# Reordering of projection tiles, dequantisation lines and envelope steps inside each attention slot on the tensor, scalar and vector engines

A Trainium2 kernel in raw Bass, reviewed for correctness before it was run.

## The reference

~~~python
import numpy as np
import jax
import jax.numpy as jnp
def _softmax(x, axis=-1):
    return jax.nn.softmax(x, axis=axis)
def _gelu(x):
    return jax.nn.gelu(x, approximate=True)
def _silu(x):
    return jax.nn.silu(x)
def _sigmoid(x):
    return jax.nn.sigmoid(x)
def _layernorm(x, axis=-1, eps=1e-05):
    m = jnp.mean(x, axis=axis, keepdims=True)
    v = jnp.var(x, axis=axis, keepdims=True)
    return (x - m) / jnp.sqrt(v + eps)
def _scatter_add(tgt, idx, src, axis=0):
    return tgt.at[idx].add(src)
def _segment_sum(src, seg, n):
    return jax.ops.segment_sum(src, seg, n)
kernel_name = 'mk_flamingo_gated_d1_seqx_r8_60bf08'
def setup_inputs(seed: int=0):
    np.random.seed(seed)
    _w = jnp.asarray
    def _rec_inputs():
        import jax
        import jax.numpy as jnp
        _rk = jax.random.key(seed)
        x = 7.22e-05 + 1 * jax.random.normal(jax.random.fold_in(_rk, 1), (8, 128, 512), jnp.float32)
        _lenS = 128 - jax.random.randint(jax.random.fold_in(_rk, 7), (8,), 0, max(1, 128 // 4) + 1, jnp.int32)
        _lenS2 = 128 - jax.random.randint(jax.random.fold_in(_rk, 8), (8,), 0, max(1, 128 // 4) + 1, jnp.int32)
        _ctx_4096P = jax.random.normal(jax.random.fold_in(_rk, 11), (8, 16, 512), jnp.float32)
        _ctx_4096c = jax.random.dirichlet(jax.random.fold_in(_rk, 511), 0.3 * jnp.ones((16,), jnp.float32), (8, 128))
        _ctx_4096t = jnp.einsum('bsk,bkd->bsd', _ctx_4096c, _ctx_4096P)
        _ctx_4096t = _ctx_4096t * jax.lax.rsqrt(jnp.mean(jnp.square(_ctx_4096t)) + 1e-12) * 0.953939
        ctx_4096 = 4.13588e-05 + 0.999923 * (_ctx_4096t + 0.3 * jax.random.normal(jax.random.fold_in(_rk, 611), (8, 128, 512), jnp.float32))
        _g = jax.random.normal(jax.random.fold_in(_rk, 9001), (2, 1), jnp.float32)
        _g = jnp.sign(_g) * jnp.maximum(jnp.abs(_g), 1.0) + (_g == 0) * 1.0
        g_xattn = _g[0]
        g_ffn = _g[1]
        return (x, ctx_4096, g_xattn, g_ffn)
    x, ctx_4096, g_xattn, g_ffn = _rec_inputs()
    def _L0_xattn_setup():
        import jax, jax.numpy as jnp
        import numpy as np
        B, S, D = (1, 256, 512)
        H, HKV, DK, DV = (32, 8, 128, 128)
        key = jax.random.key(seed)
        ks = jax.random.split(key, 7)
        std = 0.02
        return {'q': jax.random.normal(ks[0], (B, S, D), jnp.float32), 'k': jax.random.normal(ks[1], (B, S, D), jnp.float32), 'v': jax.random.normal(ks[2], (B, S, D), jnp.float32), 'Wq': jax.random.normal(ks[3], (H * DK, D), jnp.float32) * std, 'Wk': jax.random.normal(ks[4], (HKV * DK, D), jnp.float32) * std, 'Wv': jax.random.normal(ks[5], (HKV * DV, D), jnp.float32) * std, 'Wd': jax.random.normal(ks[6], (D, H * DV), jnp.float32) * std}
    _L0_xattn_all = _L0_xattn_setup()
    _L0_xattn_in = {k: v for k, v in _L0_xattn_all.items() if k in ('Wq', 'Wk', 'Wv', 'Wd')}
    del _L0_xattn_all
    def _L0_ffn_setup():
        import jax, jax.numpy as jnp
        import numpy as np
        BLOCK = 64
        NF4_CODE = jnp.array([-1.0, -0.6961928009986877, -0.5250730514526367, -0.39491748809814453, -0.28444138169288635, -0.18477343022823334, -0.09105003625154495, 0.0, 0.07958029955625534, 0.16093020141124725, 0.24611230194568634, 0.33791524171829224, 0.44070982933044434, 0.5626170039176941, 0.7229568362236023, 1.0], dtype=jnp.float32)
        def dequant_nf4(q, absmax, shape):
            w = NF4_CODE[q.reshape(-1)]
            w = w.reshape(-1, BLOCK) * absmax[:, None]
            return w.reshape(shape)
        key = jax.random.key(seed)
        ks = jax.random.split(key, 7)
        HD, M = (512, 1792)
        nblk = HD * M // BLOCK
        x = jax.random.normal(ks[0], (2, 256, HD), dtype=jnp.float32)
        gate_q = jax.random.randint(ks[1], (M, HD), 0, 16, dtype=jnp.int32)
        up_q = jax.random.randint(ks[2], (M, HD), 0, 16, dtype=jnp.int32)
        down_q = jax.random.randint(ks[3], (HD, M), 0, 16, dtype=jnp.int32)
        gate_absmax = jax.random.uniform(ks[4], (nblk,), dtype=jnp.float32) * 0.05
        up_absmax = jax.random.uniform(ks[5], (nblk,), dtype=jnp.float32) * 0.05
        down_absmax = jax.random.uniform(ks[6], (nblk,), dtype=jnp.float32) * 0.05
        return {'x': x, 'gate_q': gate_q, 'gate_absmax': gate_absmax, 'up_q': up_q, 'up_absmax': up_absmax, 'down_q': down_q, 'down_absmax': down_absmax}
    _L0_ffn_all = _L0_ffn_setup()
    _L0_ffn_in = {k: v for k, v in _L0_ffn_all.items() if k in ('gate_q', 'gate_absmax', 'up_q', 'up_absmax', 'down_q', 'down_absmax')}
    del _L0_ffn_all
    return {'x': x, 'ctx_4096': ctx_4096, 'g_xattn': g_xattn, 'g_ffn': g_ffn, 'L0_xattn_Wq': _L0_xattn_in['Wq'], 'L0_xattn_Wk': _L0_xattn_in['Wk'], 'L0_xattn_Wv': _L0_xattn_in['Wv'], 'L0_xattn_Wd': _L0_xattn_in['Wd'], 'L0_ffn_gate_q': _L0_ffn_in['gate_q'], 'L0_ffn_gate_absmax': _L0_ffn_in['gate_absmax'], 'L0_ffn_up_q': _L0_ffn_in['up_q'], 'L0_ffn_up_absmax': _L0_ffn_in['up_absmax'], 'L0_ffn_down_q': _L0_ffn_in['down_q'], 'L0_ffn_down_absmax': _L0_ffn_in['down_absmax']}
def reference(x, ctx_4096, g_xattn, g_ffn, L0_xattn_Wq, L0_xattn_Wk, L0_xattn_Wv, L0_xattn_Wd, L0_ffn_gate_q, L0_ffn_gate_absmax, L0_ffn_up_q, L0_ffn_up_absmax, L0_ffn_down_q, L0_ffn_down_absmax):
    import jax
    import jax.numpy as jnp
    def _L0_xattn_ref(q, k, v, Wq, Wk, Wv, Wd):
        import jax, jax.numpy as jnp
        import numpy as np
        B, S, D = (1, 256, 512)
        H, HKV, DK, DV = (32, 8, 128, 128)
        b, s, _ = q.shape
        exp = H // HKV
        Q = (q @ Wq.T).reshape(b, s, HKV, exp, DK)
        K = (k @ Wk.T).reshape(b, s, HKV, DK)
        V = (v @ Wv.T).reshape(b, s, HKV, DV)
        scale = DK ** (-0.5)
        scores = jnp.einsum('bqhed,bkhd->bheqk', Q, K) * scale
        causal = jnp.tril(jnp.ones((s, s), dtype=bool))
        scores = jnp.where(causal, scores, jnp.finfo(scores.dtype).min)
        probs = jax.nn.softmax(scores, axis=-1)
        attn = jnp.einsum('bheqk,bkhd->bqhed', probs, V)
        attn = attn.reshape(b, s, H * DV)
        return attn @ Wd.T
    def _L0_ffn_ref(x, gate_q, gate_absmax, up_q, up_absmax, down_q, down_absmax):
        import jax, jax.numpy as jnp
        import numpy as np
        BLOCK = 64
        NF4_CODE = jnp.array([-1.0, -0.6961928009986877, -0.5250730514526367, -0.39491748809814453, -0.28444138169288635, -0.18477343022823334, -0.09105003625154495, 0.0, 0.07958029955625534, 0.16093020141124725, 0.24611230194568634, 0.33791524171829224, 0.44070982933044434, 0.5626170039176941, 0.7229568362236023, 1.0], dtype=jnp.float32)
        def dequant_nf4(q, absmax, shape):
            w = NF4_CODE[q.reshape(-1)]
            w = w.reshape(-1, BLOCK) * absmax[:, None]
            return w.reshape(shape)
        HD = x.shape[-1]
        M = gate_q.shape[0]
        Wg = dequant_nf4(gate_q, gate_absmax, (M, HD))
        Wu = dequant_nf4(up_q, up_absmax, (M, HD))
        Wd = dequant_nf4(down_q, down_absmax, (HD, M))
        g = jnp.einsum('bsh,mh->bsm', x, Wg)
        u = jnp.einsum('bsh,mh->bsm', x, Wu)
        h = jax.nn.silu(g) * u
        return jnp.einsum('bsm,hm->bsh', h, Wd)
    x = x + jnp.tanh(g_xattn[0]) * _L0_xattn_ref(_layernorm(x, axis=-1), ctx_4096, ctx_4096, L0_xattn_Wq, L0_xattn_Wk, L0_xattn_Wv, L0_xattn_Wd)
    x = x + jnp.tanh(g_ffn[0]) * _L0_ffn_ref(_layernorm(x, axis=-1), L0_ffn_gate_q, L0_ffn_gate_absmax, L0_ffn_up_q, L0_ffn_up_absmax, L0_ffn_down_q, L0_ffn_down_absmax)
    return x
_drawn_inputs = setup_inputs
def setup_inputs(seed=0):
    import zlib
    import numpy as np
    out = dict(_drawn_inputs(seed))
    spreads = {}
    factors = {'L0_xattn_Wq': 2.952,
     'L0_xattn_Wk': 2.941,
     'L0_ffn_gate_absmax': 3.266,
     'L0_ffn_up_absmax': 3.288,
     'L0_ffn_down_absmax': 3.299}
    for name, (base, spread) in spreads.items():
        noise = np.random.default_rng([zlib.crc32(name.encode()), seed]).standard_normal(out[name].shape)
        drawn = base * np.exp(spread * noise) if base else spread * noise
        out[name] = jnp.asarray(drawn.astype(out[name].dtype))
    for name, factor in factors.items():
        out[name] = (out[name] * factor).astype(out[name].dtype)
    return out
~~~

## The kernel before

This version passed the check below.

Parts that the change does not touch are left out, as marked.

~~~python
from contextlib import ExitStack
import concourse.bass as bass
from concourse import mybir
ALU = mybir.AluOpType
ACT = mybir.ActivationFunctionType
F32 = mybir.dt.float32
F32R = mybir.dt.float32r
I32 = mybir.dt.int32
AX_X = mybir.AxisListType.X
P = 128
B, S, D = 8, 128, 512
TOK = B * S
HALF = TOK // 2
KT = D // P
NG, NE = 8, 4
M = 1792
MT = M // P
SCALE = float(P) ** -0.5
EPS = 1e-5
MASKED = -3.0e38
W_QH = KT * 2 * P
W_K = KT * P
W_D = NE * D
W_G = 2 * W_QH + W_K + W_D
W_V = KT * 2 * P
PIECE_COLS = {"q0": (0, W_QH), "q1": (W_QH, W_QH), "k": (2 * W_QH, W_K), "d0": (W_G - W_D, W_D // 2), "d1": (W_G - W_D // 2, W_D // 2),
              "v0": (W_G, W_V // 2), "v1": (W_G + W_V // 2, W_V // 2)}
PIECE = W_QH
FF_J = 3 * D
FF = MT * FF_J
CHUNKS = NG * B
CH = FF // CHUNKS
TURN, TURNS = 2 * B, NG // 2
T_LAG, O_LAG, Y_LAG, TURN_LAG = 1, 2, 3, 5
LN_T = B
TILES = ((0, "q0", 1), (0, "k", 1), (1, "q1", 1), (1, "v", 2), (2, "q0", 2), (3, "q1", 2), (3, "v", 3), (4, "q0", 3),
# ... lines 37 to 39 left out
PROJ, PROJ_AHEAD = len(TILES), 5
FIRST_TILES = (20, 22, 19, 21, 23)
PIECES = ((2, "d0"), (2, "d1"), (3, "k"), (5, "q0"), (6, "q1"),
          (10, "d0"), (10, "d1"), (11, "k"), (12, "v0"), (12, "v1"), (13, "q0"), (14, "q1"))
PIECES_AHEAD = 5
FIRST_PIECES = (10, 11, 7, 8, 9)
PAIR = 2 * P
LINE = {
# ... lines 48 to 56 left out
ACT_LINES = ((8, 9), (14, 15), (0, 1), (10, 11))
POOL_LINES = ((2, 3), (4, 5), (12, 13))
def latest(things, slot, name, *more):
    found = [n for n, (at, *what) in enumerate(things) if what == [name, *more]]
    return max([n for n in found if things[n][0] < slot], default=found[-1] - len(things))
def slot_things(things, s, ahead, last):
    return tuple(n for n, thing in enumerate(things) if thing[0] == s and (n < len(things) - ahead or not last))
def slot_tiles(s, last):
    return slot_things(TILES, s, PROJ_AHEAD, last)
def slot_pieces(s, last):
    return slot_things(PIECES, s, PIECES_AHEAD, last)
def second_tile(turn, s, last):
    if s == 0:
        return () if isinstance(turn, int) and turn == 0 else tuple(n - PROJ for n in slot_tiles(TURN - 1, False)[1:])
    return slot_tiles(s - 1, last)[1:]
def wait_past(engine, semaphore, count):
    if not isinstance(count, int) or count > 0:
        engine.wait_ge(semaphore, count)
def flamingo(nc, x, ctx_t, gates, w_groups, w_v, ff_q, ff_absmax, out):
    ff_w = nc.dram_tensor("ff_dequantised", (P, FF), F32, kind="Internal").ap()
    with ExitStack() as stack:
        def sb(name, shape, dt=F32, on=None):
            return (on or stack).enter_context(nc.sbuf_tensor(name, shape, dt))
        def sem(name):
            return stack.enter_context(nc.semaphore(name))
        banks = [stack.enter_context(nc.psum_tensor(f"bank{i}", [P, D], F32)) for i in range(8)]
# ... lines 83 to 115 left out
        absmax = sb("absmax", [P, CH], F32, attn)
        q_c = [sb(f"q_c{i}", [P, CH], F32, attn) for i in range(2)]
        w_out = sb("w_out", [P, CH], F32, attn)
        with ExitStack() as first:
            ctx_raw = sb("ctx_raw", [P, KT, TOK], F32, first)
        line = [{k: sb(f"line{k[0]}_{i}", [P, CH], F32, attn) for k in LINE if k != (6, 7)} for i in range(2)]
        pt_hi = sb("pt_hi", [P, NE, P], F32R, attn)
        pt_lo = sb("pt_lo", [P, NE, P], F32R, attn)
# ... lines 124 to 148 left out
        ctx_hi_done, ctx_split = sem("ctx_hi_done"), sem("ctx_split")
        w_hi_done, w_split = sem("w_hi_done"), sem("w_split")
        proj_done, proj_hi, proj_split = sem("proj_done"), sem("proj_hi"), sem("proj_split")
        s_done, s_masked, max_done, bias_done = sem("s_done"), sem("s_masked"), sem("max_done"), sem("bias_done")
# ... lines 153 to 155 left out
        y_done, y_added = sem("y_done"), sem("y_added")
        qc_done, act_lines, pool_lines = sem("qc_done"), sem("act_lines"), sem("pool_lines")
        env_step, env_done, w_scaled = sem("env_step"), sem("env_done"), sem("w_scaled")
        gu_hi_done, gu_split = sem("gu_hi_done"), sem("gu_split")
        g_done, u_done, silu_done, h_done = sem("g_done"), sem("u_done"), sem("silu_done"), sem("h_done")
# ... lines 161 to 166 left out
        def flat4(tile):
            return tile[:, :, :, :].rearrange("p a k m -> p (a k m)")
        def h_cols(j, t=None):
            at, n = (j * TOK, TOK) if t is None else (j * TOK + t * HALF, HALF)
            return h[:, :, :].rearrange("p j t -> p (j t)")[:, bass.ds(at, n)]
        def wq(w, kt, e):
            at = e // 2 * W_QH + (kt * 2 + e % 2) * P
            return w[:, at:at + P]
        def wk(w, kt):
            return w[:, 2 * W_QH + kt * P:2 * W_QH + (kt + 1) * P]
        def wv(w, kt):
            return w[:, W_G + kt * PAIR:W_G + (kt + 1) * PAIR]
        def wd(w, e):
            at = W_G - W_D + e * D
            return w[:, at:at + D]
        def proj_dst(n, v, k, q):
            _, name, at = TILES[n]
            if name == "v":
                return v[:, at * 2:(at + 1) * 2, :, :].rearrange("p b g d -> p (b g d)")
            if name == "k":
                return k[:, at * HALF:(at + 1) * HALF]
            heads = int(name[1]) * 2
            return q[:, at % 2, heads:heads + 2, :].rearrange("p e t -> p (e t)")
        def made(turn, n):
            return turn * PROJ + (PROJ_AHEAD + n)
        def proj_bank(n):
            return proj_ps[(PROJ_AHEAD + n) % 2]
        def nproj(turn, n):
            return turn * PROJ + (PROJ_AHEAD + n + 1)
        def npiece(turn, p):
            return turn * len(PIECES) + (PIECES_AHEAD + p + 1)
        def piece(p, w):
            at, n = PIECE_COLS[PIECES[p][1]]
            return w[:, at:at + n]
        def piece_raw(p, i):
            return w_raw[i][:, 0:PIECE_COLS[PIECES[p][1]][1]]
        def before(turn, s, lag):
            n = turn * TURN + (s - lag)
            return (None if isinstance(n, int) and not 0 <= n < NG * B else n), (s - lag) % B
        def ln_bank(done, b):
            return (proj_ps if done else y_ps)[b % 2]
        def ln_stats(dve, done, b):
            if done:
                dve.wait_ge(y_added, (NG - 1) * B + b + 1)
            else:
                dve.wait_ge(x_in[b], 16)
            nc.vector.bn_stats(stats[:, b, :], xs[:, b, :]).then_inc(stats_done, 1)
            dve.wait_ge(stats_done, done + b + 1)
            nc.vector.bn_aggr(mv[:, b, :], stats[:, b, :]).then_inc(mv_done, 1)
            dve.wait_ge(mv_done, done + b + 1)
            nc.vector.tensor_scalar(eps_var[:, b:b + 1], mv[:, b, 1:2], EPS, None, ALU.add).then_inc(eps_done, 1)
        def ln_power(pool, done, b):
            pool.wait_ge(eps_done, done + b + 1)
            nc.gpsimd.tensor_tensor(rstd[:, b:b + 1], eps_var[:, b:b + 1], minus_half[:, b:b + 1], ALU.pow).then_inc(rstd_done, 1)
        def ln_norm(dve, done, b):
            dve.wait_ge(rstd_done, done + b + 1)
            wait_past(dve, ln_turned, done + b - 1)
            nc.vector.tensor_scalar(xn[b % 2][:, :], xs[:, b, :], mv[:, b, 0:1], rstd[:, b:b + 1],
                                    ALU.subtract, ALU.mult).then_inc(xn_done, 1)
        def ln_turn(pe, done, b):
            pe.wait_ge(xn_done, done + b + 1)
# ... lines 228 to 235 left out
        def ln_low(dve, done, b):
            dve.wait_ge(ln_hi_done, done + b + 1)
            at = slice(b * P, (b + 1) * P)
            nc.vector.tensor_tensor(ln_lo[:, :, at], ln_bank(done, b)[:, :].rearrange("p (k t) -> p k t", k=KT),
                                    f32(ln_hi[:, :, at]), ALU.subtract).then_inc(ln_split, 1)
        block = stack.enter_context(nc.Block())
        @block.sync
        def _(sp):
# ... lines 244 to 274 left out
            def load_dn(j, i, free):
                if free:
                    sp.wait_ge(dn_split, j - 1)
                sp.dma_start(dn_raw[i][:, :], ff_w[:, bass.ds(j * FF_J + 2 * D, D)]).then_inc(dn_in[i], 16)
            sp.wait_ge(proj_done, nproj(TURNS - 1, latest(TILES, TURN, "k", 1)))
            sp.wait_ge(w_stored, 16 * (CHUNKS - 3))
            for i in range(2):
# ... lines 282 to 300 left out
        def _(pool):
            def load_w(turn, p, i):
                slot, name = PIECES[p]
                if name[0] == "v":
                    half = int(name[1]) * (W_V // 2)
                    src = w_v[turn + 1, :, half:half + W_V // 2]
                else:
                    at, n = PIECE_COLS[name]
                    src = w_groups[turn * 2 + (slot // B + (name[0] != "d")), :, at:at + n]
                pool.dma_start(piece_raw(p, i), src).then_inc(w_in[i], 16)
            def low_w(turn, p):
                pool.wait_ge(w_hi_done, npiece(turn, p))
                nc.gpsimd.tensor_tensor(piece(p, w_lo), piece_raw(p, (PIECES_AHEAD + p) % 2), f32(piece(p, w_hi)),
                                        ALU.subtract).then_inc(w_split, 1)
            def next_w(turn, pieces, last):
                for p in pieces:
                    low_w(turn, p)
                for p in pieces:
                    if last and p + 2 >= len(PIECES) - PIECES_AHEAD:
                        continue
                    pool.wait_ge(w_split, npiece(turn, p))
                    load_w(turn + (p + 2) // len(PIECES), (p + 2) % len(PIECES), (PIECES_AHEAD + p) % 2)
            def norm(n, i):
                pool.wait_ge(rinv_done, n + 1)
                nc.gpsimd.tensor_tensor(prob[i][:, :, :], prob[i][:, :, :], rinv[i][:, :].unsqueeze(2).to_broadcast([P, NE, P]),
                                        ALU.mult).then_inc(norm_done, 1)
            def scale(c, i, ahead):
                pool.wait_ge(qc_done, c + (1 + ahead))
                pool.wait_ge(absmax_in, (c + 1) * 32)
                wait_past(pool, w_stored, c * 16)
                pool.wait_ge(env_done, c + 1)
                nc.gpsimd.tensor_tensor(w_out[:, :], line[i][8, 9][:, :], absmax[:, :], ALU.mult).then_inc(w_scaled, 1)
            def chunk(c, i):
                if isinstance(c, int) and c < 2:
                    pool.wait_ge(qc_done, c + 1)
                else:
                    scale(c - 2, i, 2)
                for key in POOL_LINES:
                    a, o = LINE[key]
                    nc.gpsimd.tensor_scalar(line[i][key][:, :], q_c[i][:, :], a, o, ALU.mult, ALU.add).then_inc(pool_lines, 1)
            def slot(turn, s, last):
                n, b = before(turn, s, 0)
                if s < TURN:
                    chunk(n, b % 2)
                    norm(n, b % 2)
                elif s < TURN + 2:
                    scale(turn * TURN + s - 2, b % 2, 0)
                next_w(turn, slot_pieces(s, last), last)
# ... lines 349 to 368 left out
            for b in range(3):
                ln_power(pool, 0, b)
            pool.wait_ge(w_split, 1)
            load_w(-1, FIRST_PIECES[2], 0)
            ln_power(pool, 0, 3)
            pool.wait_ge(w_split, 2)
            load_w(-1, FIRST_PIECES[3], 1)
            pool.wait_ge(w_split, 3)
            load_w(-1, FIRST_PIECES[4], 0)
            for k in range(0, KT, 2):
                pool.wait_ge(ctx_hi_done, k + 1)
                nc.gpsimd.tensor_tensor(ctx_lo[:, k, :], ctx_raw[:, k, :], f32(ctx_hi[:, k, :]), ALU.subtract).then_inc(ctx_split, 1)
            for b in range(4, B):
                ln_power(pool, 0, b)
            pool.wait_ge(w_split, 4)
            load_w(0, 0, 1)
            pool.wait_ge(w_split, 5)
            load_w(0, 1, 0)
            for s in range(TURN):
# ... lines 388 to 402 left out
        def _(act):
            def high_part(p, i):
                nc.scalar.activation(piece(p, w_hi), piece_raw(p, i), ACT.Copy).then_inc(w_hi_done, 1)
            def high_w(turn, p):
                slot, name = PIECES[p]
                nth = PIECES_AHEAD + p
                act.wait_ge(w_in[nth % 2], turn * (len(PIECES) // 2 * 16) + (nth // 2 + 1) * 16)
                if name[0] == "d":
                    wait_past(act, y_done, turn * TURN + slot // B * B)
                else:
                    user = ("v", 3) if name[0] == "v" else (name, 3 if name[0] == "q" else 1)
                    wait_past(act, proj_done, nproj(turn, latest(TILES, slot, *user)))
                high_part(p, nth % 2)
            def proj_high(done, n, bank):
                act.wait_ge(proj_done, done + 1)
                nc.scalar.activation(proj_dst(n, v_hi, k_hi, q_hi), bank[:, :], ACT.Copy).then_inc(proj_hi, 1)
            def exps(n, i):
                act.wait_ge(bias_done, n + 1)
                for e in range(NE):
                    ins = nc.scalar.activation(prob[i][:, e, :], prob[i][:, e, :], ACT.Exp, bias=bias[i][:, e:e + 1],
                                               scale=SCALE, accum_out=rsum[i][:, e:e + 1])
                ins.then_inc(exp_done, 1)
            def pt_high(n):
                act.wait_ge(t_done, n + 1)
                nc.scalar.activation(flat(pt_hi), t_ps[:, :], ACT.Copy).then_inc(pt_hi_done, 1)
            def ot_high(n):
                act.wait_ge(o_done, n + 1)
                nc.scalar.activation(flat(ot_hi), o_ps[:, :], ACT.Copy).then_inc(ot_hi_done, 1)
            def chunk(c, i):
                act.wait_ge(qc_done, c + 1)
                wait_past(act, w_scaled, c - 1)
                for key in ACT_LINES:
                    fn = ACT.Relu if key == (8, 9) else ACT.Identity
                    nc.scalar.activation(line[i][key][:, :], q_c[i][:, :], fn, bias=line_at[:, key[0]:key[0] + 1],
                                         scale=LINE[key][0]).then_inc(act_lines, 1)
            def slot(turn, s, last):
                for n in second_tile(turn, s, last):
                    proj_high(made(turn, n), n, proj_bank(n))
                if s < TURN:
                    n, b = before(turn, s, 0)
                    exps(n, b % 2)
                n, _ = before(turn, s, O_LAG)
                if n is not None:
                    ot_high(n)
                n, _ = before(turn, s, T_LAG)
                if n is not None:
                    pt_high(n)
                for p in slot_pieces(s, last):
                    high_w(turn, p)
                if s < TURN:
                    chunk(turn * TURN + s, s % 2)
                for n in slot_tiles(s, last)[:1]:
                    proj_high(made(turn, n), n, proj_bank(n))
                if last and s - TURN_LAG >= B:
                    ln_high(act, LN_T, s - TURN_LAG - B)
            def first_piece(i):
                act.wait_ge(w_in[i % 2], (i // 2 + 1) * 16)
                high_part(FIRST_PIECES[i], i % 2)
            def first_tile(i):
                proj_high(i, FIRST_TILES[i], proj_ps[i % 2])
            act.wait_ge(line_at_set, len(ACT_LINES))
            first_piece(0)
            for b in range(2):
                ln_high(act, 0, b)
            first_piece(1)
            for b in range(2, 4):
                ln_high(act, 0, b)
            first_piece(2)
            for k in range(KT):
                act.wait_ge(ctx_in[k], 16)
                nc.scalar.activation(ctx_hi[:, k, :], ctx_raw[:, k, :], ACT.Copy).then_inc(ctx_hi_done, 1)
                if k < 2:
                    first_tile(k)
            first_piece(3)
            first_piece(4)
            for i in range(2, PROJ_AHEAD):
                first_tile(i)
                for b in range(2 * i, min(2 * i + 2, B)):
                    ln_high(act, 0, b)
            act.wait_ge(gates_in, 16)
            nc.scalar.activation(gate[:, :], gate_raw[:, :], ACT.Tanh).then_inc(gate_done, 1)
            for s in range(TURN):
                slot(0, s, False)
            with act.Fori(1, TURNS - 1) as turn:
                for s in range(TURN):
                    slot(turn, s, False)
            def high_gu(j, i, pair):
                act.wait_ge(gu_in[i], (pair + 1) * 16)
                wait_past(act, u_done, 2 * (j - 1))
                nc.scalar.activation(flat4(gu_hi[i]), gu_raw[i][:, :], ACT.Copy).then_inc(gu_hi_done, 1)
            for s in range(TURN + TURN_LAG):
                slot(TURNS - 1, s, True)
                if TURN <= s < TURN + 2:
# ... lines 496 to 514 left out
                for i in range(2):
                    silus(jj * 2 + i, i)
            act.wait_ge(h_done, 2 * MT)
            for i in range(2):
                down_parts(0, i)
            with act.Fori(1, MT // 2) as jj:
                for i in range(2):
                    down_parts(jj, i)
        @block.vector
        def _(dve):
            def proj_low(done, n, bank):
                dve.wait_ge(proj_hi, done + 1)
                nc.vector.tensor_tensor(proj_dst(n, v_lo, k_lo, q_lo), bank[:, :],
                                        f32(proj_dst(n, v_hi, k_hi, q_hi)), ALU.subtract).then_inc(proj_split, 1)
            def softmax(n, i):
                dve.wait_ge(s_done, n + 1)
                nc.vector.tensor_tensor(prob[i][:, :, :], s_ps[i][:, :].rearrange("p (e k) -> p e k", e=NE),
                                        mask[:, :].unsqueeze(1).to_broadcast([P, NE, P]), ALU.add).then_inc(s_masked, 1)
                dve.wait_ge(s_masked, n + 1)
                nc.vector.tensor_reduce(bias[i][:, :], prob[i][:, :, :], AX_X, ALU.max).then_inc(max_done, 1)
                dve.wait_ge(max_done, n + 1)
                nc.vector.tensor_scalar(bias[i][:, :], bias[i][:, :], -SCALE, None, ALU.mult).then_inc(bias_done, 1)
            def rinvs(n, i):
                dve.wait_ge(exp_done, n + 1)
                nc.vector.reciprocal(rinv[i][:, :], rsum[i][:, :]).then_inc(rinv_done, 1)
            def pt_low(n):
                dve.wait_ge(pt_hi_done, n + 1)
                nc.vector.tensor_tensor(flat(pt_lo), t_ps[:, :], f32(flat(pt_hi)), ALU.subtract).then_inc(pt_split, 1)
            def ot_low(n):
                dve.wait_ge(ot_hi_done, n + 1)
                nc.vector.tensor_tensor(flat(ot_lo), o_ps[:, :], f32(flat(ot_hi)), ALU.subtract).then_inc(ot_split, 1)
            def add_y(n, b):
                dve.wait_ge(y_done, n + 1)
                nc.vector.scalar_tensor_tensor(xs[:, b, :], y_ps[b % 2][:, :], gate[:, 0:1], xs[:, b, :],
                                               ALU.mult, ALU.add).then_inc(y_added, 1)
            def codes(c, i):
                dve.wait_ge(q_in, (c + 1) * 16)
                nc.vector.tensor_scalar(q_c[i][:, :], q_raw[:, :], -7.0, None, ALU.add).then_inc(qc_done, 1)
            def envelope(c, i, steps):
                up, low = line[i][8, 9], line[i][0, 1]
                if steps == "first":
                    dve.wait_ge(act_lines, (c + 1) * 4)
                    nc.vector.tensor_tensor(up[:, :], up[:, :], line[i][14, 15][:, :], ALU.max).then_inc(env_step, 1)
                    dve.wait_ge(pool_lines, (c + 1) * 3)
                    nc.vector.tensor_tensor(low[:, :], low[:, :], line[i][2, 3][:, :], ALU.min).then_inc(env_step, 1)
                    return
                dve.wait_ge(env_step, c * 6 + 1)
                nc.vector.tensor_tensor(up[:, :], up[:, :], line[i][10, 11][:, :], ALU.max).then_inc(env_step, 1)
                dve.wait_ge(env_step, c * 6 + 2)
                nc.vector.tensor_tensor(low[:, :], low[:, :], line[i][4, 5][:, :], ALU.min).then_inc(env_step, 1)
                dve.wait_ge(env_step, c * 6 + 3)
                nc.vector.tensor_tensor(up[:, :], up[:, :], line[i][12, 13][:, :], ALU.max).then_inc(env_step, 1)
                dve.wait_ge(env_step, c * 6 + 4)
                nc.vector.scalar_tensor_tensor(low[:, :], q_c[i][:, :], LINE[6, 7][0], low[:, :],
                                               ALU.mult, ALU.min).then_inc(env_step, 1)
                dve.wait_ge(env_step, c * 6 + 6)
                nc.vector.scalar_tensor_tensor(up[:, :], low[:, :], 0.0, up[:, :], ALU.min, ALU.add).then_inc(env_done, 1)
            def slot(turn, s, last):
                if s < TURN:
                    n, b = before(turn, s, 0)
                    softmax(n, b % 2)
                for n in second_tile(turn, s, last):
                    proj_low(made(turn, n), n, proj_bank(n))
                chunk, i = before(turn, s, 1) if s <= TURN else (None, 0)
                if chunk is not None:
                    envelope(chunk, i % 2, "first")
                n, b = before(turn, s, Y_LAG)
                if n is not None:
                    add_y(n, b)
                if s < TURN:
                    n, b = before(turn, s, 0)
                    rinvs(n, b % 2)
                n, _ = before(turn, s, O_LAG)
                if n is not None:
                    ot_low(n)
                n, _ = before(turn, s, T_LAG)
                if n is not None:
                    pt_low(n)
                if last and B + Y_LAG <= s < TURN + Y_LAG:
                    ln_stats(dve, LN_T, s - Y_LAG - B)
                if last and B + Y_LAG + 1 <= s < TURN + Y_LAG + 1:
                    ln_norm(dve, LN_T, s - Y_LAG - 1 - B)
                if chunk is not None:
                    envelope(chunk, i % 2, "rest")
                if s < (TURN - 1 if last else TURN):
                    codes(turn * TURN + (s + 1), (s + 1) % 2)
                for n in slot_tiles(s, last)[:1]:
                    proj_low(made(turn, n), n, proj_bank(n))
                if last and s - TURN_LAG >= B:
                    ln_low(dve, LN_T, s - TURN_LAG - B)
            def first_piece(i):
                dve.wait_ge(w_hi_done, i + 1)
                nc.vector.tensor_tensor(piece(FIRST_PIECES[i], w_lo), piece_raw(FIRST_PIECES[i], i % 2),
                                        f32(piece(FIRST_PIECES[i], w_hi)), ALU.subtract).then_inc(w_split, 1)
            def first_tile(i):
                proj_low(i, FIRST_TILES[i], proj_ps[i % 2])
            for key in ACT_LINES:
                nc.vector.memset(line_at[:, key[0]:key[0] + 1], LINE[key][1]).then_inc(line_at_set, 1)
            def first_ln(b):
                if b < B:
                    ln_stats(dve, 0, b)
                if 1 <= b <= B:
                    ln_norm(dve, 0, b - 1)
                if b >= 2:
                    ln_low(dve, 0, b - 2)
            for b in range(3):
                first_ln(b)
            first_piece(0)
            first_ln(3)
            first_piece(1)
            first_ln(4)
            first_piece(2)
            for k in range(1, KT, 2):
                dve.wait_ge(ctx_hi_done, k + 1)
                nc.vector.tensor_tensor(ctx_lo[:, k, :], ctx_raw[:, k, :], f32(ctx_hi[:, k, :]), ALU.subtract).then_inc(ctx_split, 1)
                first_tile(k // 2)
            first_piece(3)
            first_piece(4)
            first_ln(5)
            for i in range(2, PROJ_AHEAD):
                first_tile(i)
                for b in range(2 * i + 2, min(2 * i + 4, B + 2)):
                    first_ln(b)
            codes(0, 0)
            dve.wait_ge(gate_done, 1)
            dve.wait_ge(mask_done, 1)
            for s in range(TURN):
                slot(0, s, False)
# ... lines 643 to 648 left out
            with dve.Fori(0, MT // 2) as jj:
                for i in range(2):
                    j = jj * 2 + i
                    for t in range(2):
                        dve.wait_ge(silu_done, 2 * j + (t + 1))
                        dve.wait_ge(u_done, 2 * j + (t + 1))
                        nc.vector.tensor_tensor(h_cols(j, t), u_ps[i][t][:, :], silu[t][:, :], ALU.mult).then_inc(h_done, 1)
            dve.wait_ge(h_done, 2 * MT)
            with dve.Fori(0, MT // 2) as jj:
                for i in range(2):
                    j = jj * 2 + i
                    dve.wait_ge(hh_done, j + 1)
                    nc.vector.tensor_tensor(h_lo[i][:, :], h_cols(j), f32(h_hi[i][:, :]), ALU.subtract).then_inc(h_split, 1)
            for b in range(B):
                dve.wait_ge(fin_ready, b + 1)
                nc.vector.scalar_tensor_tensor(xs[:, b, :], banks[b][:, :], gate[:, 1:2], xs[:, b, :],
                                               ALU.mult, ALU.add).then_inc(fin_done, 1)
        @block.tensor
        def _(pe):
            def product(dst, terms):
# ... lines 669 to 672 left out
                return mm
            def project(done, n, dst):
                wait_past(pe, proj_split, done - 1)
                _, name, at = TILES[n]
                if name == "v":
                    for t in range(2):
                        toks = slice((at * 2 + t) * P, (at * 2 + t + 1) * P)
                        mm = product(dst[:, t * PAIR:(t + 1) * PAIR],
                                     [(ctx_hi[:, k, toks], ctx_lo[:, k, toks], wv(w_hi, k), wv(w_lo, k)) for k in range(KT)])
                elif name == "k":
                    cols = slice(at * HALF, (at + 1) * HALF)
                    mm = product(dst[:, :], [(wk(w_hi, k), wk(w_lo, k), ctx_hi[:, k, cols], ctx_lo[:, k, cols]) for k in range(KT)])
                else:
                    cols = slice(at * PAIR, (at + 1) * PAIR)
                    for t in range(2):
                        e = int(name[1]) * 2 + t
                        mm = product(dst[:, t * PAIR:(t + 1) * PAIR],
                                     [(wq(w_hi, k, e), wq(w_lo, k, e), ln_hi[:, k, cols], ln_lo[:, k, cols]) for k in range(KT)])
                mm.then_inc(proj_done, 1)
            def scores(n, b):
                wait_past(pe, s_masked, n - 1)
                at = slice(b % 2 * P, (b % 2 + 1) * P)
                keys = slice(b * P, (b + 1) * P)
                for e in range(NE):
                    mm = product(s_ps[b % 2][:, e * P:(e + 1) * P],
                                 [(q_hi[:, b // 2 % 2, e, at], q_lo[:, b // 2 % 2, e, at], k_hi[:, keys], k_lo[:, keys])])
                mm.then_inc(s_done, 1)
            def turn_over(n, i):
                pe.wait_ge(norm_done, n + 1)
                wait_past(pe, pt_split, n)
                for e in range(NE):
                    mm = nc.tensor.transpose(t_ps[:, e * P:(e + 1) * P], prob[i][:, e, :], ident[:, :])
                mm.then_inc(t_done, 1)
            def attend(n, b, of):
                pe.wait_ge(pt_split, n + 1)
                wait_past(pe, ot_split, n)
                product(o_ps[:, :], [(v_hi[:, b, of, :], v_lo[:, b, of, :], flat(pt_hi), flat(pt_lo))]).then_inc(o_done, 1)
            def out_project(n, b, half_of_wd):
                pe.wait_ge(ot_split, n + 1)
                wait_past(pe, y_added, n - 1)
                for e in range(NE):
                    if b == 0 and e % 2 == 0:
                        pe.wait_ge(w_split, half_of_wd[e // 2])
                    nc.tensor.matmul(y_ps[b % 2][:, :], ot_hi[:, e, :], wd(w_lo, e), start=(e == 0), stop=False)
                    nc.tensor.matmul(y_ps[b % 2][:, :], ot_lo[:, e, :], wd(w_hi, e), start=False, stop=False)
                    mm = nc.tensor.matmul(y_ps[b % 2][:, :], ot_hi[:, e, :], wd(w_hi, e), start=False, stop=(e == NE - 1))
                mm.then_inc(y_done, 1)
            def slot(turn, s, last):
                if s < TURN:
                    n, b = before(turn, s, 0)
                    if b % 2 == 0:
                        pe.wait_ge(proj_split, nproj(turn, latest(TILES, s, "q1", b // 2)))
                    scores(n, b)
                n, b = before(turn, s, Y_LAG)
                if n is not None:
                    out_project(n, b, [npiece(turn, latest(PIECES, s, name)) for name in ("d0", "d1")])
                n, b = before(turn, s, O_LAG)
                if n is not None:
                    if O_LAG <= s < B + O_LAG and b % 2 == 0:
                        pe.wait_ge(proj_split, nproj(turn, latest(TILES, s, "v", b // 2)))
                    attend(n, b, (s - O_LAG) // B % 2)
                n, b = before(turn, s, T_LAG)
                if n is not None:
                    turn_over(n, b % 2)
                for t in slot_tiles(s, last):
                    _, name, at = TILES[t]
                    if at == 0:
                        pe.wait_ge(w_split, npiece(turn, latest(PIECES, s, "v1" if name == "v" else name)))
                    project(made(turn, t), t, proj_bank(t))
                if last and s == B + TURN_LAG:
                    pe.wait_ge(proj_split, nproj(turn, latest(TILES, s, "q0", 3)))
                if last and 0 <= s - TURN_LAG - B < 6:
                    ln_turn(pe, LN_T, s - TURN_LAG - B)
            pe.wait_ge(ident_done, 1)
            for b in range(2):
                ln_turn(pe, 0, b)
            pe.wait_ge(ln_split, 2)
            for i in range(PROJ_AHEAD):
                if i == 2:
                    for b in range(2, 4):
                        ln_turn(pe, 0, b)
                    pe.wait_ge(ctx_split, KT)
                pe.wait_ge(w_split, i + 1 if i < 3 else 5)
                project(i, FIRST_TILES[i], proj_ps[i % 2])
                for b in range(2 * i, min(2 * i + 2, B)):
                    if i >= 2:
                        ln_turn(pe, 0, b)
            pe.wait_ge(ln_split, B)
            for s in range(TURN):
                slot(0, s, False)
            with pe.Fori(1, TURNS - 1) as turn:
                for s in range(TURN):
                    slot(turn, s, False)
            for s in range(TURN + Y_LAG):
                slot(TURNS - 1, s, True)
            def hidden_tile(i, a, t):
                cols = slice(t * HALF, (t + 1) * HALF)
                product((g_ps, u_ps)[a][i][t][:, :], [(gu_hi[i][:, a, k, :], gu_lo[i][:, a, k, :], ln_hi[:, k, cols], ln_lo[:, k, cols])
                                                      for k in range(KT)]).then_inc((g_done, u_done)[a], 1)
            def hidden(j, i):
                pe.wait_ge(gu_split, j + 1)
                wait_past(pe, h_done, 2 * (j - 1))
                for a in range(2):
                    for t in range(2):
                        hidden_tile(i, a, t)
            pe.wait_ge(gu_split, 1)
            pe.wait_ge(ln_split, LN_T + B // 2)
            hidden_tile(0, 0, 0)
            ln_turn(pe, LN_T, 6)
# ... lines 782 to 790 left out
            pe.wait_ge(h_done, 2 * MT)
            def down(jj, first, last):
                for i in range(2):
                    j = jj * 2 + i
                    pe.wait_ge(dn_split, j + 1)
                    pe.wait_ge(h_split, j + 1)
                    for b in range(B):
                        toks = slice(b * P, (b + 1) * P)
                        nc.tensor.matmul(banks[b][:, :], h_hi[i][:, toks], dn_lo[i][:, :], start=(first and i == 0), stop=False)
                        nc.tensor.matmul(banks[b][:, :], h_lo[i][:, toks], dn_hi[i][:, :], start=False, stop=False)
                        mm = nc.tensor.matmul(banks[b][:, :], h_hi[i][:, toks], dn_hi[i][:, :], start=False, stop=(last and i == 1))
                        if last and i == 1:
                            mm.then_inc(fin_ready, 1)
                    if not (last and i == 1):
                        mm.then_inc(down_done, 1)
            down(0, True, False)
# ... lines 807 to 809 left out
_INS = ['x', 'ctx_4096', 'g_xattn', 'g_ffn', 'L0_xattn_Wq', 'L0_xattn_Wk', 'L0_xattn_Wv', 'L0_xattn_Wd',
# ... lines 811 to 831 left out
def kernel(**inputs):
# ... lines 833 to 837 left out
    args = {k: nc.dram_tensor(f"in_{k}", v.shape, mybir.dt.from_np(v.dtype), kind="ExternalInput").ap() for k, v in laid.items()}
    out = nc.dram_tensor("out_0_dram", (B, S, D), F32, kind="ExternalOutput").ap()
# ... lines 840 to 843 left out
~~~

## The change

Each attention slot overlaps the softmax chain of one batch with projection tiles for later batches and with one chunk of NF4 dequantisation. The change issues a slot's first projection tile right after `scores`, and splits that tile right after `exps` and `rinvs`, so that TensorE has work while the softmax runs. ScalarE computes its dequantisation lines before the attention copies. The seven envelope steps are spread over three places in VectorE's slot, with the same arithmetic and the same semaphore counts.

~~~diff
--- before.py
+++ after.py
@@ -440,20 +440,20 @@
                     proj_high(made(turn, n), n, proj_bank(n))
                 if s < TURN:
                     n, b = before(turn, s, 0)
                     exps(n, b % 2)
+                for n in slot_tiles(s, last)[:1]:
+                    proj_high(made(turn, n), n, proj_bank(n))
+                if s < TURN:
+                    chunk(turn * TURN + s, s % 2)
                 n, _ = before(turn, s, O_LAG)
                 if n is not None:
                     ot_high(n)
                 n, _ = before(turn, s, T_LAG)
                 if n is not None:
                     pt_high(n)
                 for p in slot_pieces(s, last):
                     high_w(turn, p)
-                if s < TURN:
-                    chunk(turn * TURN + s, s % 2)
-                for n in slot_tiles(s, last)[:1]:
-                    proj_high(made(turn, n), n, proj_bank(n))
                 if last and s - TURN_LAG >= B:
                     ln_high(act, LN_T, s - TURN_LAG - B)
             def first_piece(i):
                 act.wait_ge(w_in[i % 2], (i // 2 + 1) * 16)
@@ -551,40 +551,43 @@
                 dve.wait_ge(q_in, (c + 1) * 16)
                 nc.vector.tensor_scalar(q_c[i][:, :], q_raw[:, :], -7.0, None, ALU.add).then_inc(qc_done, 1)
             def envelope(c, i, steps):
                 up, low = line[i][8, 9], line[i][0, 1]
-                if steps == "first":
-                    dve.wait_ge(act_lines, (c + 1) * 4)
-                    nc.vector.tensor_tensor(up[:, :], up[:, :], line[i][14, 15][:, :], ALU.max).then_inc(env_step, 1)
-                    dve.wait_ge(pool_lines, (c + 1) * 3)
-                    nc.vector.tensor_tensor(low[:, :], low[:, :], line[i][2, 3][:, :], ALU.min).then_inc(env_step, 1)
-                    return
-                dve.wait_ge(env_step, c * 6 + 1)
-                nc.vector.tensor_tensor(up[:, :], up[:, :], line[i][10, 11][:, :], ALU.max).then_inc(env_step, 1)
-                dve.wait_ge(env_step, c * 6 + 2)
-                nc.vector.tensor_tensor(low[:, :], low[:, :], line[i][4, 5][:, :], ALU.min).then_inc(env_step, 1)
-                dve.wait_ge(env_step, c * 6 + 3)
-                nc.vector.tensor_tensor(up[:, :], up[:, :], line[i][12, 13][:, :], ALU.max).then_inc(env_step, 1)
-                dve.wait_ge(env_step, c * 6 + 4)
-                nc.vector.scalar_tensor_tensor(low[:, :], q_c[i][:, :], LINE[6, 7][0], low[:, :],
-                                               ALU.mult, ALU.min).then_inc(env_step, 1)
-                dve.wait_ge(env_step, c * 6 + 6)
-                nc.vector.scalar_tensor_tensor(up[:, :], low[:, :], 0.0, up[:, :], ALU.min, ALU.add).then_inc(env_done, 1)
+                for step in steps:
+                    if step < 2:
+                        dve.wait_ge(*((act_lines, (c + 1) * 4), (pool_lines, (c + 1) * 3))[step])
+                    else:
+                        dve.wait_ge(env_step, c * 6 + (6 if step == 6 else step - 1))
+                    if step in (0, 2, 4):
+                        of = line[i][{0: (14, 15), 2: (10, 11), 4: (12, 13)}[step]]
+                        nc.vector.tensor_tensor(up[:, :], up[:, :], of[:, :], ALU.max).then_inc(env_step, 1)
+                    elif step in (1, 3):
+                        of = line[i][{1: (2, 3), 3: (4, 5)}[step]]
+                        nc.vector.tensor_tensor(low[:, :], low[:, :], of[:, :], ALU.min).then_inc(env_step, 1)
+                    elif step == 5:
+                        nc.vector.scalar_tensor_tensor(low[:, :], q_c[i][:, :], LINE[6, 7][0], low[:, :],
+                                                       ALU.mult, ALU.min).then_inc(env_step, 1)
+                    else:
+                        nc.vector.scalar_tensor_tensor(up[:, :], low[:, :], 0.0, up[:, :], ALU.min, ALU.add).then_inc(env_done, 1)
             def slot(turn, s, last):
                 if s < TURN:
                     n, b = before(turn, s, 0)
                     softmax(n, b % 2)
                 for n in second_tile(turn, s, last):
                     proj_low(made(turn, n), n, proj_bank(n))
                 chunk, i = before(turn, s, 1) if s <= TURN else (None, 0)
                 if chunk is not None:
-                    envelope(chunk, i % 2, "first")
+                    envelope(chunk, i % 2, range(2))
+                if s < TURN:
+                    n, b = before(turn, s, 0)
+                    rinvs(n, b % 2)
+                for n in slot_tiles(s, last)[:1]:
+                    proj_low(made(turn, n), n, proj_bank(n))
+                if chunk is not None:
+                    envelope(chunk, i % 2, range(2, 4))
                 n, b = before(turn, s, Y_LAG)
                 if n is not None:
                     add_y(n, b)
-                if s < TURN:
-                    n, b = before(turn, s, 0)
-                    rinvs(n, b % 2)
                 n, _ = before(turn, s, O_LAG)
                 if n is not None:
                     ot_low(n)
                 n, _ = before(turn, s, T_LAG)
@@ -594,13 +597,11 @@
                     ln_stats(dve, LN_T, s - Y_LAG - B)
                 if last and B + Y_LAG + 1 <= s < TURN + Y_LAG + 1:
                     ln_norm(dve, LN_T, s - Y_LAG - 1 - B)
                 if chunk is not None:
-                    envelope(chunk, i % 2, "rest")
+                    envelope(chunk, i % 2, range(4, 7))
                 if s < (TURN - 1 if last else TURN):
                     codes(turn * TURN + (s + 1), (s + 1) % 2)
-                for n in slot_tiles(s, last)[:1]:
-                    proj_low(made(turn, n), n, proj_bank(n))
                 if last and s - TURN_LAG >= B:
                     ln_low(dve, LN_T, s - TURN_LAG - B)
             def first_piece(i):
                 dve.wait_ge(w_hi_done, i + 1)
@@ -716,14 +717,21 @@
                     nc.tensor.matmul(y_ps[b % 2][:, :], ot_hi[:, e, :], wd(w_lo, e), start=(e == 0), stop=False)
                     nc.tensor.matmul(y_ps[b % 2][:, :], ot_lo[:, e, :], wd(w_hi, e), start=False, stop=False)
                     mm = nc.tensor.matmul(y_ps[b % 2][:, :], ot_hi[:, e, :], wd(w_hi, e), start=False, stop=(e == NE - 1))
                 mm.then_inc(y_done, 1)
+            def tiles(turn, numbers, s):
+                for t in numbers:
+                    _, name, at = TILES[t]
+                    if at == 0:
+                        pe.wait_ge(w_split, npiece(turn, latest(PIECES, s, "v1" if name == "v" else name)))
+                    project(made(turn, t), t, proj_bank(t))
             def slot(turn, s, last):
                 if s < TURN:
                     n, b = before(turn, s, 0)
                     if b % 2 == 0:
                         pe.wait_ge(proj_split, nproj(turn, latest(TILES, s, "q1", b // 2)))
                     scores(n, b)
+                tiles(turn, slot_tiles(s, last)[:1], s)
                 n, b = before(turn, s, Y_LAG)
                 if n is not None:
                     out_project(n, b, [npiece(turn, latest(PIECES, s, name)) for name in ("d0", "d1")])
                 n, b = before(turn, s, O_LAG)
@@ -733,13 +741,9 @@
                     attend(n, b, (s - O_LAG) // B % 2)
                 n, b = before(turn, s, T_LAG)
                 if n is not None:
                     turn_over(n, b % 2)
-                for t in slot_tiles(s, last):
-                    _, name, at = TILES[t]
-                    if at == 0:
-                        pe.wait_ge(w_split, npiece(turn, latest(PIECES, s, "v1" if name == "v" else name)))
-                    project(made(turn, t), t, proj_bank(t))
+                tiles(turn, slot_tiles(s, last)[1:], s)
                 if last and s == B + TURN_LAG:
                     pe.wait_ge(proj_split, nproj(turn, latest(TILES, s, "q0", 3)))
                 if last and 0 <= s - TURN_LAG - B < 6:
                     ln_turn(pe, LN_T, s - TURN_LAG - B)
~~~

## The check

The check is the build for the chip, then a run in the instruction-level simulator with its race detector on. The run must end, and the outputs must be finite and agree with the reference within bounds. The ways it can end:

A. it passes
B. a data race: two accesses to the same memory (SBUF, PSUM or DRAM) that nothing orders, a PSUM bank conflict among them
C. a semaphore race: a wait that different increments can meet, or an increment or clear that is not ordered with a wait and can change what the wait sees
D. deadlock or hang: instructions wait on each other for ever, whether the build finds the cycle, the simulator stops, or the run times out
E. NaN or inf turns up in an output or on the way
F. wrong values: finite, but they differ from the reference by more than the check allows
G. a read of memory that was never written or still holds another tile's data, or an access out of bounds
H. the build refuses the kernel: no space, an operand or instruction that the hardware rules do not allow, or a check of the builder such as low-precision accumulation
I. the chip stops the program with an error

## The review, before the run

TILES[8:] and parts of the SP, Pool, ACT and DVE streams are not shown. The visible indices give 24 tiles, with 19–23 being k0, q0 0, v, q1 0, v.

**Overwriting q, k and v.** `proj_high` waits only on `proj_done`, so PE order protects the old contents. The first tile now runs after `scores(s)` but before `attend(s-2)`.
- On PE, q and k are read only by `scores`. Tile (2,"q0",2) replaces q[0], last read in slot 1. Tile (0,"q0",1) replaces q[1], last read in slot 15. A k0 tile needs a piece from slot 3 or 11, so it runs in slot 4 or later, or 12 or later. Keys 0–3 are last read in slots 3 and 11.
- v is read by `attend`. Tile (1,"v",2) replaces batches 4 and 5, last attended in slots 14 and 15. Tile (3,"v",3) replaces 6 and 7, last attended in slots 0 and 1. The v pieces arrive in slot 12 and the q pieces in 13 and 14, so the next turn's v tiles fall in slot 14 or 15. Batches 0–3 are attended by slot 13. Moving any of these tiles ahead of its own slot's `attend` is harmless.

**Projection banks.** `project` keeps `wait_past(pe, proj_split, done - 1)`. For a first tile N this needs N-2, normally the first tile of the previous slot and already split there. A second tile needs N-1, whose low part follows `softmax(s)` at the latest. PE, ACT and DVE all take `[:1]` and `[1:]` of one list, so tile numbers and counts agree.

**LN tail in the last turn.** `ln_turn` 0 uses proj_ps[0] after the explicit q0 3 wait in slot 13. `ln_turn` 1 uses proj_ps[1] in slot 14, where `scores` has waited for q1 3. The earlier `proj_low` only helps.

**Weaker implied order.** `proj_split` no longer implies that `add_y`, `ot_low` and `pt_low` of that slot are done. Each reuse has its own wait: `y_added, n - 1`, `ot_split, n` and `pt_split, n`. Weight pieces still wait on `proj_done` or `y_done`.

**Deadlock.**
- PE's first tile waits on `w_split` for a piece of an earlier slot, so it needs Pool and ACT only up to slot s-1.
- ACT `chunk(s)`, now before `ot_high`, waits on `qc_done >= s+1`, which `codes(s)` supplies in DVE slot s-1. It also waits on `w_scaled >= s-1`, which Pool supplies at the start of slot s. That scale needs `env_done` of chunk s-2, finished in DVE slot s-1.
- DVE's first low part needs ACT's high part, which needs only PE's tile. No edge returns to later work of slot s.
- The hidden SP order could break this if the absmax load for chunk s-2 came after the q load that waits for `codes(s+1)`. That would be an odd lag.

**Envelope.** Steps 0–5 add six to `env_step`; step 6 adds one to `env_done`. Steps 2, 3, 4 and 5 wait for c*6+1, 2, 3 and 4, and step 6 for c*6+6, exactly as before. The operand pairs match the old code. `codes(s+1)` still follows step 5 and step 6's wait for c*6+6, which counts step 5, and steps 0 and 1 have waited for the ACT and Pool lines, so q_c is free.

**line buffers.** ACT rewrites line[s%2] only after `w_scaled`, which follows `env_done` for chunk s-2. The buffers that reuse ctx_raw's space are safe in slot 0: `exps(0)` precedes the chunk and follows PE's wait on `ctx_split, KT`.

**prob, rsum, rinv and bias.** `scores(n)` still follows `turn_over(n-2)`, which waited on `norm_done`. `rinvs` stays between `softmax(n)` and `softmax(n+1)`.

**FFN buffers.** SP waits for k1's `proj_done` and for 61 stored chunks. The latter implies DVE through the envelope of slot 13, which covers at least as much ACT and PE work as before.

**Numerics, shapes, space.** The operations, operands and allocations are unchanged. Loop variables do not clobber `chunk` or `i` on DVE.

Least trusted: ACT's chunk ahead of `ot_high`, because part of its chain runs through the hidden SP stream.

A 90%, B 4%, C 1%, D 3%, E 0.3%, F 0.7%, G 0.4%, H 0.5%, I 0.1%.
Forecast: A.

## The result

The version passed the check.

## Which parts matter

Each of these was run through the same check:

- the change without its part at lines 452 to 571 (from `if s < TURN:`) of the kernel before: failed with a data race ("RaceCondition: Single-core race (core 0) / WRITE(line8_0) without proper synchronization with prior op WRITE(line8_0) which is Activation instruction #29, but this WRITE is only synchronized with Activation instructions through #23. / Prior Instruction I-1146 : ACT Activation wait:S[qc_done]>=1 out=[dt.float32@line8_0_set:[[336, 128], [1, 336]]] in=[dt.float32@q_c0_set:[[336, 128], [1, 336]], dt.float32@line_at_set+8:[[16, 128], [1, 1]], 0.08134990185499191, 0] func=ActivationFunctionType.Relu  update:S[act_lines]++1")
- the change without its part at lines 726 to 741 (from `n, b = before(turn, s, Y_LAG)`) of the kernel before: passed the check

## Why

The change moves work inside a slot and keeps every count, so the risks are repeated or missing work, implied order that is lost, and new waiting cycles.

**Line buffers on ACT.** `chunk` rewrites `line[i]` every second slot, and `wait_past(act, w_scaled, c - 1)` orders that against the previous use. `w_scaled` at c-1 means that Pool has scaled chunk c-2, after `pool.wait_ge(env_done, c + 1)` on that chunk's own number. The rule assumes one `chunk` per slot.

The first run with a part left out breaks that. It keeps the new early `chunk` and `proj_high` and also the old late ones, together with the old `envelope`. It fails on `line8_0`.

Counting one instruction for each `ln_high`, ACT issues 5 pieces, 8 LN copies, 4 ctx copies and 5 tiles, then Tanh as #23. The four Exps are #24 to #27, the slot 0 tile is #28 and the Relu is #29, which is the tool's number. ACT's wait on `bias_done` in `exps(0)` covers DVE past `dve.wait_ge(gate_done, 1)`, hence ACT through #23.

DVE reaches `envelope` first in slot 1, after `rinvs` in slot 0 has waited for #27. The old `envelope`, called with a range and never with "first", would then wait for an `env_step` that nothing raises, a second fault that the tool did not report. So the unnamed WRITE should be the second Relu of slot 0. This run shows that the removal belongs to the move. It does not test the new order itself.

**ACT's chunk ahead of `ot_high`.** ACT's wait on `w_scaled` now stands before `ot_high` in slot s. Its holder is the `scale` that opens Pool's slot s. That needs `codes(s)` and `envelope(chunk, i % 2, range(4, 7))` for chunk s-2, both in DVE's slot s-1. What DVE needs there from ACT is issued by slot s-1, so no cycle closes among the printed streams.

A slip of one slot would close one. If steps 4 to 6 of chunk s-2 ran in DVE's slot s after `ot_low`, DVE would stop at `ot_low` for `ot_hi_done`. ACT would be stopped in `chunk`, ahead of `ot_high`, for work that DVE has behind `ot_low` (not run).

**Envelope.** `range(2)`, `range(2, 4)` and `range(4, 7)` cover steps 0 to 6 once: six `env_step` and one `env_done` per chunk, as before. A missed step among 0 to 5 would leave the wait for `c * 6 + 6` short (not run). That same wait puts step 5's read of `q_c` before `codes` writes the buffer again.

**Projection tiles.** `wait_past(pe, proj_split, done - 1)` still guards the two banks. ACT and DVE handle `second_tile` before the first tile, so `proj_hi` and `proj_split` grow in tile order. Putting the first tile ahead of it would let one tile's count release another (not run).

An early tile follows `scores` on PE, so q and k keep their order. The visible v tiles, `(1, "v", 2)` and `(3, "v", 3)`, are second in their slots and stay behind `attend`.

The second run leaves PE's tiles at the end of the slot and passes. The ACT and DVE moves therefore pass the check without PE's move, and PE's early tile is not needed for that.

**Not settled.** No run moves only ACT or only DVE. The rest of TILES and the SP stream are left out, so their share of the proof is the pass of the whole version.

## On a chip

No time is shown for either version, so whether the earlier tiles shorten a slot is open. The Trainium skill's page on PSUM says that two engines meeting in one bank and quadrant raise an error and can return wrong data, so a chip relies on the same semaphore waits that the simulator accepted; no chip run is shown.

## The review in hindsight

The forecast was right. The deciding step was the deadlock trace: `chunk(s)` needs `w_scaled >= s-1`, and "That scale needs `env_done` of chunk s-2, finished in DVE slot s-1." This placed the DVE work that ACT waits for one slot earlier, with Pool's `scale` at the start of the waiter's own slot. The line-buffer paragraph also named the wait that guards `line8_0`, the buffer on which the first partial run fails.

One statement is right but wider than the change. The review says that "Moving any of these tiles ahead of its own slot's `attend` is harmless", but `(1, "v", 2)` and `(3, "v", 3)` are `[1:]` tiles and do not move ahead of it. Reading `slot_tiles(s, last)[:1]` against the visible TILES row closes those two cases without the slot arithmetic.

The remaining doubt went to the SP stream, which could not be traced.

## What to carry to other kernels

When work moves inside an engine's stream, check that the old copy is gone and that each call still runs once per trip. Here a version that issued the lines at both places failed with a data race, because the guarding wait was written for one write per slot. Moves on different engines need not depend on each other: ACT and DVE passed with PE's tiles left at the end of the slot.
